# Scheduling of the third degree-count group: an earlier slot and a new PSUM bank, with a conditional recount for irregular graphs among the last groups

A Trainium2 kernel in raw Bass, reviewed for correctness before it was run.

## The reference

~~~python
import numpy as np
import jax
import jax.numpy as jnp
def _softmax(x, axis=-1):
    return jax.nn.softmax(x, axis=axis)
def _gelu(x):
    return jax.nn.gelu(x, approximate=True)
def _silu(x):
    return jax.nn.silu(x)
def _sigmoid(x):
    return jax.nn.sigmoid(x)
def _layernorm(x, axis=-1, eps=1e-05):
    m = jnp.mean(x, axis=axis, keepdims=True)
    v = jnp.var(x, axis=axis, keepdims=True)
    return (x - m) / jnp.sqrt(v + eps)
def _scatter_add(tgt, idx, src, axis=0):
    return tgt.at[idx].add(src)
def _segment_sum(src, seg, n):
    return jax.ops.segment_sum(src, seg, n)
kernel_name = 'mk_gnn_preln_d2_gnn_r8_20d13c'
def setup_inputs(seed: int=0):
    np.random.seed(seed)
    _w = jnp.asarray
    def _rec_inputs():
        import jax
        import jax.numpy as jnp
        _gk = jax.random.key(seed)
        x = -6.985e-05 + 0.9998 * jax.random.normal(jax.random.fold_in(_gk, 1), (1250, 512), jnp.float32)
        src = jax.random.randint(jax.random.fold_in(_gk, 2), (20000,), 0, 1250, jnp.int32)
        dst = jax.random.randint(jax.random.fold_in(_gk, 3), (20000,), 0, 1250, jnp.int32)
        _o = jnp.argsort(dst, stable=True)
        src = src[_o]
        dst = dst[_o]
        return (x, src, dst)
    x, src, dst = _rec_inputs()
    def _L0_gnn_setup():
        import jax, jax.numpy as jnp
        import numpy as np
        B = 32
        MAXN = 256
        HEADS = 8
        DH = 64
        M = 256
        D = 512
        EPS = 1e-05
        KEPS = 1e-06
        def _batchnorm(x, g, b):
            mu = jnp.mean(x, axis=0)
            var = jnp.mean((x - mu) ** 2, axis=0)
            return (x - mu) * jax.lax.rsqrt(var + EPS) * g + b
        def _forward(x, batch, edge_index, norm1_g, norm1_b, norm2_g, norm2_b, W_conv, b_conv, Wq, Wk, Wv, Wo, proj):
            N = x.shape[0]
            E = edge_index.shape[1]
            h = x
            xn = _batchnorm(x, norm1_g, norm1_b)
            msg = xn[edge_index[0]]
            agg = jax.ops.segment_sum(msg, edge_index[1], num_segments=N)
            deg = jax.ops.segment_sum(jnp.ones((E,), x.dtype), edge_index[1], num_segments=N)
            agg = agg / jnp.maximum(deg, 1.0)[:, None]
            conv_out = jax.nn.relu(agg @ W_conv + b_conv)
            counts = jax.ops.segment_sum(jnp.ones((N,), jnp.int32), batch, num_segments=B)
            offsets = jnp.concatenate([jnp.zeros((1,), jnp.int32), jnp.cumsum(counts)[:-1]])
            pos = jnp.arange(N, dtype=jnp.int32) - offsets[batch]
            h_dense = jnp.zeros((B, MAXN, D), x.dtype).at[batch, pos].set(h)
            mask = jnp.zeros((B, MAXN), bool).at[batch, pos].set(True)
            def heads(t, W):
                return (t @ W).reshape(B, MAXN, HEADS, DH).transpose(0, 2, 1, 3)
            q, k, v = (heads(h_dense, Wq), heads(h_dense, Wk), heads(h_dense, Wv))
            scale = DH ** (-0.25)
            def phi(t, is_query):
                t = t * scale
                u = jnp.einsum('bhnd,md->bhnm', t, proj)
                diag = 0.5 * jnp.sum(t * t, axis=-1, keepdims=True)
                if is_query:
                    m_ = jnp.max(u, axis=-1, keepdims=True)
                else:
                    m_ = jnp.max(u, axis=(-2, -1), keepdims=True)
                return jnp.exp(u - diag - jax.lax.stop_gradient(m_)) / np.sqrt(M) + KEPS
            qf = phi(q, True)
            kf = phi(k, False) * mask[:, None, :, None]
            vm = v * mask[:, None, :, None]
            kv = jnp.einsum('bhnm,bhnd->bhmd', kf, vm)
            z = 1.0 / (jnp.einsum('bhnm,bhm->bhn', qf, kf.sum(axis=2)) + KEPS)
            attn = jnp.einsum('bhnm,bhmd->bhnd', qf, kv) * z[..., None]
            attn = attn.transpose(0, 2, 1, 3).reshape(B, MAXN, D) @ Wo
            h_attn = attn[batch, pos]
            return _batchnorm(conv_out + h_attn + h, norm2_g, norm2_b)
        key = jax.random.key(seed)
        ks = jax.random.split(key, 10)
        sizes = 1024 + np.arange(B) * 131 % 1025
        N = int(sizes.sum())
        E = N * 8
        batch = jnp.asarray(np.repeat(np.arange(B), sizes), dtype=jnp.int32)
        edge_index = jax.random.randint(ks[0], (2, E), 0, N, dtype=jnp.int32)
        s = 1.0 / np.sqrt(D)
        return {'x': jax.random.normal(ks[1], (N, D), jnp.float32), 'batch': batch, 'edge_index': edge_index, 'norm1_g': jnp.ones((D,), jnp.float32), 'norm1_b': jnp.zeros((D,), jnp.float32), 'norm2_g': jnp.ones((D,), jnp.float32), 'norm2_b': jnp.zeros((D,), jnp.float32), 'W_conv': jax.random.normal(ks[2], (D, D), jnp.float32) * s, 'b_conv': jnp.zeros((D,), jnp.float32), 'Wq': jax.random.normal(ks[3], (D, D), jnp.float32) * s, 'Wk': jax.random.normal(ks[4], (D, D), jnp.float32) * s, 'Wv': jax.random.normal(ks[5], (D, D), jnp.float32) * s, 'Wo': jax.random.normal(ks[6], (D, D), jnp.float32) * s, 'proj': jax.random.normal(ks[7], (M, DH), jnp.float32)}
    _L0_gnn_all = _L0_gnn_setup()
    _L0_gnn_in = {k: v for k, v in _L0_gnn_all.items() if k in ('norm1_g', 'norm1_b', 'norm2_g', 'norm2_b', 'W_conv', 'b_conv', 'Wq', 'Wk', 'Wv', 'Wo', 'proj')}
    del _L0_gnn_all
    def _L1_gnn_setup():
        import jax, jax.numpy as jnp
        import numpy as np
        BN_EPS = 1e-05
        def batch_norm(h, gamma, beta):
            mu = jnp.mean(h, axis=0)
            var = jnp.var(h, axis=0)
            return (h - mu) * jax.lax.rsqrt(var + BN_EPS) * gamma + beta
        key = jax.random.key(seed)
        ks = jax.random.split(key, 6)
        N, E, dim = (6250, 200000, 512)
        hidden = dim * 2
        x = jax.random.normal(ks[0], (N, dim), dtype=jnp.float32)
        edge_index = jax.random.randint(ks[1], (2, E), 0, N, dtype=jnp.int64)
        s1 = 1.0 / np.sqrt(dim)
        s2 = 1.0 / np.sqrt(hidden)
        return {'x': x, 'edge_index': edge_index, 'eps': jnp.float32(0.0), 'W1': jax.random.uniform(ks[2], (dim, hidden), jnp.float32, -s1, s1), 'b1': jnp.zeros((hidden,), jnp.float32), 'g1': jnp.ones((hidden,), jnp.float32), 'be1': jnp.zeros((hidden,), jnp.float32), 'W2': jax.random.uniform(ks[3], (hidden, dim), jnp.float32, -s2, s2), 'b2': jnp.zeros((dim,), jnp.float32), 'g2': jnp.ones((dim,), jnp.float32), 'be2': jnp.zeros((dim,), jnp.float32)}
    _L1_gnn_all = _L1_gnn_setup()
    _L1_gnn_in = {k: v for k, v in _L1_gnn_all.items() if k in ('eps', 'W1', 'b1', 'g1', 'be1', 'W2', 'b2', 'g2', 'be2')}
    del _L1_gnn_all
    return {'x': x, 'src': src, 'dst': dst, 'L0_gnn_norm1_g': _L0_gnn_in['norm1_g'], 'L0_gnn_norm1_b': _L0_gnn_in['norm1_b'], 'L0_gnn_norm2_g': _L0_gnn_in['norm2_g'], 'L0_gnn_norm2_b': _L0_gnn_in['norm2_b'], 'L0_gnn_W_conv': _L0_gnn_in['W_conv'], 'L0_gnn_b_conv': _L0_gnn_in['b_conv'], 'L0_gnn_Wq': _L0_gnn_in['Wq'], 'L0_gnn_Wk': _L0_gnn_in['Wk'], 'L0_gnn_Wv': _L0_gnn_in['Wv'], 'L0_gnn_Wo': _L0_gnn_in['Wo'], 'L0_gnn_proj': _L0_gnn_in['proj'], 'L1_gnn_eps': _L1_gnn_in['eps'], 'L1_gnn_W1': _L1_gnn_in['W1'], 'L1_gnn_b1': _L1_gnn_in['b1'], 'L1_gnn_g1': _L1_gnn_in['g1'], 'L1_gnn_be1': _L1_gnn_in['be1'], 'L1_gnn_W2': _L1_gnn_in['W2'], 'L1_gnn_b2': _L1_gnn_in['b2'], 'L1_gnn_g2': _L1_gnn_in['g2'], 'L1_gnn_be2': _L1_gnn_in['be2']}
def reference(x, src, dst, L0_gnn_norm1_g, L0_gnn_norm1_b, L0_gnn_norm2_g, L0_gnn_norm2_b, L0_gnn_W_conv, L0_gnn_b_conv, L0_gnn_Wq, L0_gnn_Wk, L0_gnn_Wv, L0_gnn_Wo, L0_gnn_proj, L1_gnn_eps, L1_gnn_W1, L1_gnn_b1, L1_gnn_g1, L1_gnn_be1, L1_gnn_W2, L1_gnn_b2, L1_gnn_g2, L1_gnn_be2):
    import jax
    import jax.numpy as jnp
    def _L0_gnn_ref(x, batch, edge_index, norm1_g, norm1_b, norm2_g, norm2_b, W_conv, b_conv, Wq, Wk, Wv, Wo, proj):
        import jax, jax.numpy as jnp
        import numpy as np
        B = 32
        MAXN = 256
        HEADS = 8
        DH = 64
        M = 256
        D = 512
        EPS = 1e-05
        KEPS = 1e-06
        def _batchnorm(x, g, b):
            mu = jnp.mean(x, axis=0)
            var = jnp.mean((x - mu) ** 2, axis=0)
            return (x - mu) * jax.lax.rsqrt(var + EPS) * g + b
        def _forward(x, batch, edge_index, norm1_g, norm1_b, norm2_g, norm2_b, W_conv, b_conv, Wq, Wk, Wv, Wo, proj):
            N = x.shape[0]
            E = edge_index.shape[1]
            h = x
            xn = _batchnorm(x, norm1_g, norm1_b)
            msg = xn[edge_index[0]]
            agg = jax.ops.segment_sum(msg, edge_index[1], num_segments=N)
            deg = jax.ops.segment_sum(jnp.ones((E,), x.dtype), edge_index[1], num_segments=N)
            agg = agg / jnp.maximum(deg, 1.0)[:, None]
            conv_out = jax.nn.relu(agg @ W_conv + b_conv)
            counts = jax.ops.segment_sum(jnp.ones((N,), jnp.int32), batch, num_segments=B)
            offsets = jnp.concatenate([jnp.zeros((1,), jnp.int32), jnp.cumsum(counts)[:-1]])
            pos = jnp.arange(N, dtype=jnp.int32) - offsets[batch]
            h_dense = jnp.zeros((B, MAXN, D), x.dtype).at[batch, pos].set(h)
            mask = jnp.zeros((B, MAXN), bool).at[batch, pos].set(True)
            def heads(t, W):
                return (t @ W).reshape(B, MAXN, HEADS, DH).transpose(0, 2, 1, 3)
            q, k, v = (heads(h_dense, Wq), heads(h_dense, Wk), heads(h_dense, Wv))
            scale = DH ** (-0.25)
            def phi(t, is_query):
                t = t * scale
                u = jnp.einsum('bhnd,md->bhnm', t, proj)
                diag = 0.5 * jnp.sum(t * t, axis=-1, keepdims=True)
                if is_query:
                    m_ = jnp.max(u, axis=-1, keepdims=True)
                else:
                    m_ = jnp.max(u, axis=(-2, -1), keepdims=True)
                return jnp.exp(u - diag - jax.lax.stop_gradient(m_)) / np.sqrt(M) + KEPS
            qf = phi(q, True)
            kf = phi(k, False) * mask[:, None, :, None]
            vm = v * mask[:, None, :, None]
            kv = jnp.einsum('bhnm,bhnd->bhmd', kf, vm)
            z = 1.0 / (jnp.einsum('bhnm,bhm->bhn', qf, kf.sum(axis=2)) + KEPS)
            attn = jnp.einsum('bhnm,bhmd->bhnd', qf, kv) * z[..., None]
            attn = attn.transpose(0, 2, 1, 3).reshape(B, MAXN, D) @ Wo
            h_attn = attn[batch, pos]
            return _batchnorm(conv_out + h_attn + h, norm2_g, norm2_b)
        return _forward(x, batch, edge_index, norm1_g, norm1_b, norm2_g, norm2_b, W_conv, b_conv, Wq, Wk, Wv, Wo, proj)
    def _L1_gnn_ref(x, edge_index, eps, W1, b1, g1, be1, W2, b2, g2, be2):
        import jax, jax.numpy as jnp
        import numpy as np
        BN_EPS = 1e-05
        def batch_norm(h, gamma, beta):
            mu = jnp.mean(h, axis=0)
            var = jnp.var(h, axis=0)
            return (h - mu) * jax.lax.rsqrt(var + BN_EPS) * gamma + beta
        N = x.shape[0]
        src, dst = (edge_index[0], edge_index[1])
        agg = jax.ops.segment_sum(x[src], dst, num_segments=N)
        h = (1.0 + eps) * x + agg
        h = jax.nn.relu(batch_norm(h @ W1 + b1, g1, be1))
        h = h @ W2 + b2
        h = jax.nn.relu(batch_norm(h, g2, be2))
        return x + h
    edge_index = jnp.stack([src, dst])
    batch0 = jnp.zeros((1250,), jnp.int32)
    h = jnp.maximum(_layernorm(x, axis=-1), 0.0)
    x = x + _L0_gnn_ref(h, batch0, edge_index, L0_gnn_norm1_g, L0_gnn_norm1_b, L0_gnn_norm2_g, L0_gnn_norm2_b, L0_gnn_W_conv, L0_gnn_b_conv, L0_gnn_Wq, L0_gnn_Wk, L0_gnn_Wv, L0_gnn_Wo, L0_gnn_proj)
    h = jnp.maximum(_layernorm(x, axis=-1), 0.0)
    x = x + _L1_gnn_ref(h, edge_index, L1_gnn_eps, L1_gnn_W1, L1_gnn_b1, L1_gnn_g1, L1_gnn_be1, L1_gnn_W2, L1_gnn_b2, L1_gnn_g2, L1_gnn_be2)
    return x
_drawn_inputs = setup_inputs
def setup_inputs(seed=0):
    import zlib
    import numpy as np
    out = dict(_drawn_inputs(seed))
    spreads = {'L0_gnn_norm1_g': (1.0, 0.2),
     'L0_gnn_norm1_b': (0.0, 0.1),
     'L0_gnn_norm2_g': (1.0, 0.2),
     'L0_gnn_norm2_b': (0.0, 0.1),
     'L0_gnn_b_conv': (0.0, 0.1),
     'L1_gnn_b1': (0.0, 2.0),
     'L1_gnn_g1': (1.0, 0.2),
     'L1_gnn_be1': (0.0, 0.394),
     'L1_gnn_b2': (0.0, 2.0),
     'L1_gnn_g2': (1.0, 0.2),
     'L1_gnn_be2': (0.0, 0.307)}
    factors = {'L0_gnn_Wq': 29.768,
     'L0_gnn_Wk': 3.614,
     'L0_gnn_Wv': 29.464,
     'L0_gnn_Wo': 29.856,
     'L0_gnn_proj': 32.568}
    for name, (base, spread) in spreads.items():
        noise = np.random.default_rng([zlib.crc32(name.encode()), seed]).standard_normal(out[name].shape)
        drawn = base * np.exp(spread * noise) if base else spread * noise
        out[name] = jnp.asarray(drawn.astype(out[name].dtype))
    for name, factor in factors.items():
        out[name] = (out[name] * factor).astype(out[name].dtype)
    return out
~~~

## The kernel before

This version passed the check below.

Parts that the change does not touch are left out, as marked.

~~~python
from contextlib import ExitStack
import concourse.bass as bass
from concourse import mybir
F32 = mybir.dt.float32
F32R = mybir.dt.float32r
F16 = mybir.dt.float16
F8 = mybir.dt.float8e4
I32 = mybir.dt.int32
U8 = mybir.dt.uint8
ALU = mybir.AluOpType
ACT = mybir.ActivationFunctionType
AX = mybir.AxisListType
P = 128
KIB = 1024
N, D, HID, E = 1250, 512, 1024, 20000
HEADS, DH, M, MAXN = 8, 64, 256, 256
LN_EPS = BN_EPS = 1e-5
KEPS = 1e-6
T = 10
L = N // T
FB = D // P
HB = HID // P
EROW = E // L
GRAN = 32
GPR = EROW // GRAN
REACH = 8
WIDE = (GPR - 1 + REACH) * GRAN
W = 50
NW = N // W
LANE = 10
LANES = N // LANE
LPW = W // LANE
CPL = T * LANE
CODES = LPW * CPL
CHUNKS = REACH * GRAN // P
JOBS = LPW * CHUNKS
FAR = 2
PAD_DST = 2000
TILE_BASE = 1500
COLS = [(0, 450), (450, 400), (850, 400)]
NC = len(COLS)
Y_TILES = [(0, 1), (1, 2), (2, 4), (4, 6), (6, 8), (8, 10)]
Y_PIECES = [(a * L, b * L) for a, b in Y_TILES]
Y_OF = [next(j for j, (a, b) in enumerate(Y_TILES) if a <= i < b) for i in range(T)]
TILE_SHIFT, TILE_MUL = 17, 1049
assert all(d * TILE_MUL >> TILE_SHIFT == d // L for d in range(N))
assert L * T == N and W * NW == N and LANE * LANES == N and CODES <= 512 and EROW * L == E and GPR * GRAN == EROW
assert JOBS * CPL == FAR * CODES and PAD_DST >= N + LANE and LANES == L
PARAMS = [("n1g", FB), ("n1b", FB), ("n2g", FB), ("n2b", FB), ("bc", FB),
          ("b1", HB), ("g1", HB), ("be1", HB), ("b2", FB), ("g2", FB), ("be2", FB)]
NPAR = sum(n for _, n in PARAMS)
PAR0 = {}
for _n, _k in PARAMS:
    PAR0[_n] = sum(k for _, k in PARAMS[:len(PAR0)])
SLOTS = [s.split() for s in (
    "hT0 hT1 hT2 K0", "K1", "hT3 hT4 PT Q0", "hT5 hT6 N1 Q1 hT7", "hT8 N0 hT9 UK0", "P", "FR UQ0 V0", "MX0 V1", "QT0",
    "G0 UK1", "KV0 UQ1 G1", "O0 G2", "G3 MX1", "QT1 G4", "KV1 UK2 G5", "O1 UQ2 G6", "G7",
    "MX2 G8", "QT2 G9", "KV2 UK3 D0", "O2 UQ3 A00 A10", "MX3 A20", "QT3 A30 F1", "KV3 D1 A01",
    "O3 A11", "TA0 TA1 A21 WO0 WO1")]
SQ_AT, SPLIT_AT, H_AT, EDGES_OF_AT = 4, 7, 7, 18
SPARE = {"start": 18, "chosen": 7, "hT0": 3, "hT1": 2, "hT2": 3}
ROWS_AFTER = {0: (4,), 1: (5, 6), 2: (7,), 3: (8, 9)}
LONE_FROM = 8
COUNT_BANK = [t % 2 if t < LONE_FROM else 0 for t in range(NW)]
COUNT_PREV = [max((u for u in range(t) if COUNT_BANK[u] == COUNT_BANK[t]), default=None) for t in range(NW)]
LAST_IN_1 = max(t for t in range(NW) if COUNT_BANK[t])
assert len(SLOTS) == NW + 1
LAST = "A31 F2 D2 A02 A12 A22 A32 A33".split()
LAST_COLS = {"A32": (850, 300), "A33": (1150, 100)}
def unit_cols(name):
    return LAST_COLS.get(name, COLS[min(int(name[2]), NC - 1)])
A1_FIRST = [(f, c) for f in (0, 1) for c in range(NC)]
A1_REST = [(f, c) for c in range(NC) for f in (2, 3)]
FIRST_TILES = 2
PAIR_BANKS = {f"UK{g}": (2, 3) for g in range(4)} | {f"{u}{g}": (4, 5) for g in range(4) for u in ("UQ", "QT")}
LONE_BANKS = {name: bank for bank, names in enumerate((
    "", "G1 G3 G5 G7 G9 A00 A20 A01 A21", "K0 N1 D1 TA0", "K1 F1 TA1", "PT Q1 WO0", "Q0 N0 WO1",
    "hT0 hT2 hT4 hT6 hT8 P MX0 MX1 MX2 MX3 KV0 KV1 KV2 KV3 O0 O1 O2 O3",
    "hT1 hT3 hT5 hT7 hT9 FR V0 V1 G0 G2 G4 G6 G8 D0 A10 A30 A11"))
    for name in names.split()}
LAST_BANKS = (6, 4, 0, 1, 2, 3, 7, 5)
assert len(LAST_BANKS) == len(LAST)
def plan_banks():
    place, used = {}, [0] * 8
    def take(name, bank):
        place[name] = (bank, used[bank])
        used[bank] += 1
    take("chosen1", 2)
    take("chosen0", 4)
    take("firsts", 3)
    for slot in SLOTS:
        for name in slot:
            if name in PAIR_BANKS:
                for bank in PAIR_BANKS[name]:
                    take(f"{name}.{bank % 2}", bank)
            elif name in LONE_BANKS:
                take(name, LONE_BANKS[name])
    for name, bank in zip(LAST, LAST_BANKS):
        take(name, bank)
    for n, (f, c) in enumerate(A1_FIRST):
        take(f"B{f}{c}", n)
# ... lines 102 to 125 left out
RAW = [name for slot in SLOTS for name in slot if name[0] == "A"]
OUT_TILES = [(0, 4), (4, 8), (8, 10)]
END_TILES = [(0, 2), (2, 4), (4, 6), (6, 8), (8, 10)]
END_ORDER, END_BANKS, END_DVE = (1, 0, 3, 2, 4), (7, 0, 1, 2, 6), (1, 3)
# ... lines 130 to 133 left out
PLACE = plan_banks()
class Own:
    def __init__(self, eng, sem):
        self.eng, self.sem, self.n = eng, sem, 0
    def mark(self, ins):
        self.n += 1
        ins.then_inc(self.sem, 1)
        return self.n
    def after(self, n):
        self.eng.wait_ge(self.sem, n)
    def step(self, ins):
        self.after(self.mark(ins))
def gnn_kernel(nc, x, src, dst, params, eps, w_conv, wq, wk, wv, wo, proj, w1, w2, out):
    with ExitStack() as ctx:
        sems = {}
        def sem(name):
            if name not in sems:
                sems[name] = ctx.enter_context(nc.semaphore(name))
            return sems[name]
        def place(name, shape, dt, kib):
            pad = nc.sbuf_tensor(name + "_at", [P, int(kib * KIB)], U8)
            pad.__enter__()
            it = nc.sbuf_tensor(name, shape, dt)
# ... lines 157 to 209 left out
        AT = place("AT", [L, T, N], F16, 8)
# ... lines 211 to 216 left out
        S = place("S", [P, 2, JOBS, P], F16, 116.75)
# ... lines 218 to 238 left out
        HR = T
# ... lines 240 to 283 left out
        banks = [ctx.enter_context(nc.psum_tensor(f"bank{i}", [P, 512], F32)) for i in range(8)]
        full = [sem(f"full{i}") for i in range(8)]
        free = [sem(f"free{i}") for i in range(8)]
        def open_group(eng, name):
            bank, turn = PLACE[name]
            if turn:
                eng.wait_ge(free[bank], turn)
            return banks[bank]
        def close_group(ins, name):
            ins.then_inc(full[PLACE[name][0]], 1)
        def read_group(eng, name):
            bank, turn = PLACE[name]
            eng.wait_ge(full[bank], turn + 1)
            return banks[bank]
        def free_group(ins, name):
            ins.then_inc(free[PLACE[name][0]], 1)
        def counts_of(t):
            return banks[COUNT_BANK[t]][0:L, 0:CODES].rearrange("p (d a) -> p a d", a=T)
# ... lines 302 to 315 left out
        EDGE_LOADS = ((0, 112, WIDE), (112, L - 114, WIDE), (L - 2, 1, 2 * EROW), (L - 1, 1, EROW))
        def w_t(w):
            return w.rearrange("(k p) n -> p k n", p=P)
        ROWS = (slice(0, 112), slice(112, L))
# ... lines 320 to 333 left out
        NCONST = 10
        block = ctx.enter_context(nc.Block())
        @block.sync
        def _(sp):
# ... lines 338 to 353 left out
            sp.dma_start(wC[:], w_t(w_conv)).then_inc(sem("d_wC"), 16)
            sp.wait_ge(full[PLACE["K1"][0]], PLACE["K1"][1] + 1)
            sp.dma_start(wB[:], w_t(wv)).then_inc(sem("d_wB"), 16)
            sp.wait_ge(full[PLACE["Q1"][0]], PLACE["Q1"][1] + 1)
            sp.dma_start(wA[:], w_t(wo)).then_inc(sem("d_wA"), 16)
            sp.wait_ge(full[PLACE["V1"][0]], PLACE["V1"][1] + 1)
            sp.dma_start(w1_s[1][:], w_t(w1)[:, 2:4, :]).then_inc(sem("d_w11"), 16)
            sp.wait_ge(sem("s_wcl"), 1)
            sp.wait_ge(full[PLACE["G0"][0]], PLACE["G0"][1] + 1)
            sp.dma_start(w1_s[0][:], w_t(w1)[:, 0:2, :]).then_inc(sem("d_w10"), 16)
            sp.wait_ge(sem("s_win"), NW)
            for half in range(2):
                sp.dma_start(w2_s[half][:], w_t(w2)[:, 4 * half:4 * half + 4, :]).then_inc(sem(f"d_w2{half}"), 16)
            sp.wait_ge(full[PLACE["WO1"][0]], PLACE["WO1"][1] + 1)
            sp.wait_ge(sem("s_w1l"), 2)
            for half in range(2):
# ... lines 370 to 379 left out
        def _(pool):
            own = Own(pool, sem("own_pool"))
            pool.memset(ones16[:], 1.0).then_inc(sem("s_ones"), 1)
            pool.iota(lane_from[:], [[LANE, LANES]], base=0, channel_multiplier=0,
                      allow_small_or_imprecise_dtypes=True).then_inc(sem("s_from"), 1)
# ... lines 385 to 423 left out
            own.step(pool.tensor_scalar(wcol[:, 1:2], wcol[:, 0:1], 1e-30, None, ALU.add))
            pool.tensor_tensor(wscale[:], wcol[:, 1:2], minus_half[:, 0:1], ALU.pow).then_inc(sem("s_wscale"), 1)
            pool.wait_ge(sem("s_mv1"), 1)
            batch_scales(0, FB, pcol("n1g", 0, FB), pcol("n1b", 0, FB), sem("s_bn1"))
# ... lines 428 to 431 left out
            def normed(i):
                if i == 2:
                    pool.wait_ge(full[PLACE["G0"][0]], PLACE["G0"][1] + 1)
                if i >= 3:
                    pool.wait_ge(sem("s_hns"), i - 2)
                s, b = (bn_s, bn_t) if i else (bn_0[:, 0, :], bn_0[:, 1, :])
                pool.wait_ge(free[PLACE[f"hT{i}"][0]], PLACE[f"hT{i}"][1] + 1)
                for f in range(FB):
                    ins = pool.tensor_scalar(hn[:, i % 2, f, :], hT[:, f, i * L:(i + 1) * L], s[:, f:f + 1], b[:, f:f + 1],
# ... lines 441 to 493 left out
        def _(act):
# ... lines 495 to 511 left out
            SCALE = float(DH) ** -0.25
            def attention(name):
# ... lines 514 to 532 left out
                elif name[:2] == "MX":
                    g = int(name[2])
                    act.wait_ge(sem("s_nbk"), g + 1)
                    if g == 0:
                        act.wait_ge(full[PLACE["hT9"][0]], PLACE["hT9"][1] + 1)
                    if g >= 2:
                        act.wait_ge(full[PLACE[f"KV{g - 2}"][0]], PLACE[f"KV{g - 2}"][1] + 1)
                    for j, h in enumerate(heads_of(name)):
                        ps = read_group(act, f"UK{g}.{j}")
# ... lines 542 to 549 left out
                elif name[:2] == "UQ":
                    g = int(name[2])
                    if g:
                        act.wait_ge(full[PLACE[f"QT{g - 1}.1"][0]], PLACE[f"QT{g - 1}.1"][1] + 1)
                    else:
                        act.wait_ge(full[PLACE["hT5"][0]], PLACE["hT5"][1] + 1)
                    for j, h in enumerate(heads_of(name)):
                        act.wait_ge(sem("s_nbq"), h + 1)
# ... lines 558 to 568 left out
                elif name[:2] == "QT":
                    g = int(name[2])
                    if g:
                        act.wait_ge(full[PLACE[f"O{g - 1}"][0]], PLACE[f"O{g - 1}"][1] + 1)
                    for j in range(2):
                        ps = read_group(act, f"{name}.{j}")
# ... lines 575 to 584 left out
            def conv_weights_high():
                act.wait_ge(sem("s_wscale"), 1)
                act.activation(wC_hi[:], wC[:], ACT.Identity, scale=wscale[:, 0:1]).then_inc(sem("s_wch"), 1)
            def weight_squares(layer, half):
                raw_w, junk = ((w1_s, sq1), (w2_s, sq2))[layer]
# ... lines 590 to 614 left out
            rows(3)
            attention("K0")
            def counts_out(name):
                c = int(name[-1])
                c0, w = COLS[c]
                ps = read_group(act, name)
                if name[0] == "D":
                    free_group(copy(rdb[:, c0:c0 + w], ps[:, 0:w]), name)
                else:
                    n = RAW.index(name)
                    if n >= 2:
                        act.wait_ge(sem("s_raw"), n - 1)
                    free_group(copy(raw[:, n % 2, 0:w], ps[:, 0:w]), name)
            def late(name):
                return name[:2] in ("UQ", "MX")
            for t in range(len(SLOTS)):
                for name in [n for n in SLOTS[t] if not late(n)] if t else ():
                    if name == "FR":
                        ps = read_group(act, name)
                        copy(wcol[:, 0:1], ps[:, 0:1], 1.0 / D).then_inc(sem("s_fr"), 1)
                        act.wait_ge(sem("s_fr"), 1)
                        act.sem_inc(free[PLACE[name][0]], 1)
                    elif name == "F1":
                        weight_mean(0)
                    elif name[0] == "G":
                        conv_high(int(name[1]))
                    elif name[0] in "AD":
                        counts_out(name)
                    else:
                        attention(name)
                for i in ROWS_AFTER.get(t, ()):
                    rows(i)
                if t == SQ_AT:
                    conv_weights()
                if t < NW:
                    act.wait_ge(sem("s_win"), t + 1)
                    copy(at_of(AT, t), counts_of(t)).then_inc(sem("s_at"), 1)
                if "FR" in SLOTS[t]:
                    conv_weights_high()
                if t in SQ1_AT:
                    if t == SQ1_AT[0]:
                        act.wait_ge(full[PLACE["UQ3.1"][0]], PLACE["UQ3.1"][1] + 1)
                    weight_squares(0, SQ1_AT.index(t))
                if t in HIGH1_AT:
                    weight_high(0, HIGH1_AT.index(t))
                for name in SLOTS[t]:
                    if late(name):
                        attention(name)
            act.wait_ge(sem("s_win"), NW)
            act.wait_ge(full[PLACE["O3"][0]], PLACE["O3"][1] + 1)
            for half in range(2):
                weight_squares(1, half)
# ... lines 667 to 687 left out
            for i in range(T):
                act.wait_ge(sem("s_rsb"), i + 1)
                if i >= 3:
                    act.wait_ge(sem("s_x1h"), i - 2)
                    act.wait_ge(sem("s_hlb"), i - 2)
                    act.wait_ge(full[7], PLACE[f"g{i - 3}"][1] + 1)
                def normed_rows(o, columns, done):
                    act.activation(o[:, columns], x1[:, i, columns], ACT.Relu,
# ... lines 696 to 747 left out
            def u_norm(f):
                act.wait_ge(sem("s_bnu"), f + 1)
                if f >= 2:
                    act.wait_ge(full[PLACE[f"out{f - 2}2"][0]], PLACE[f"out{f - 2}2"][1] + 1)
                if f == FB - 1:
                    for ci in range(NC):
                        bank, turn = PLACE[f"U{f}{ci}"]
                        act.wait_ge(free[bank], turn + 1)
                for j, (t0, t1) in enumerate(out_tiles(f)):
                    if f == FB - 1 and j in END_DVE:
# ... lines 758 to 772 left out
        def _(dve):
# ... lines 774 to 793 left out
            own.step(dve.tensor_tensor(fall[:], edge[:, 0, 0:EROW], edge[:, 0, 1:EROW + 1], ALU.is_gt))
            dve.tensor_reduce(falls[:], fall[:], AX.X, ALU.max).then_inc(sem("s_falls"), 1)
            def twice(a):
                return a.unsqueeze(2).broadcast_to([P, CHUNKS * LANES, 2])
# ... lines 798 to 801 left out
            own.step(dve.scalar_tensor_tensor(code2[:], twice(ps), float(T), twice(tile16[:]), ALU.mult, ALU.add))
            dve.wait_ge(free[PLACE["chosen1"][0]], PLACE["chosen1"][1] + 1)
            def local_destinations():
                free_group(dve.tensor_scalar(dst2[:], twice(ps), float(TILE_BASE // T), None, ALU.add), "chosen0")
            def edges_of_destinations():
                dve.wait_ge(free[PLACE["chosen0"][0]], PLACE["chosen0"][1] + 1)
                for (c0, w), ones in zip(COLS, edges_of):
                    h0, h1 = c0 // LANE, (c0 + w) // LANE
                    shape = [P, h1 - h0, LANE // 2, 2]
                    for c in range(CHUNKS):
                        dve.tensor_tensor(ones[:, c, :].rearrange("p (h q d) -> p h q d", q=LANE // 2, d=2),
                                          pairs(iota_code[:, 0:LANE]).unsqueeze(1).broadcast_to(shape),
                                          dst2[:].rearrange("p (h c) d -> p c h d", c=CHUNKS)[:, c, h0:h1]
                                          .unsqueeze(2).broadcast_to(shape),
                                          ALU.is_equal).then_inc(sem("s_edges_of"), 1)
            def irregular_flag():
                ps = read_group(dve, "firsts")
# ... lines 819 to 840 left out
            def attention(name):
                if name == "P":
                    ps = read_group(dve, name)
                    free_group(dve.tensor_copy(diag[:], ps[:, 0:32].rearrange("p (a n h) -> p a h n", a=2, n=2)), name)
                    dve.wait_ge(free[PLACE[name][0]], PLACE[name][1] + 1)
                elif name[:2] == "UK":
                    for j, h in enumerate(heads_of(name)):
                        ps = read_group(dve, f"{name}.{j}")
                        own.mark(dve.tensor_reduce(kmax1[:, h:h + 1], ps[:], AX.X, ALU.max))
                    own.after(own.n)
                    dve.sem_inc(sem("s_kmax"), 1)
                elif name[:2] == "MX":
                    g = int(name[2])
                    ps = read_group(dve, name)
                    own.step(dve.tensor_reduce(kmaxall[:, 2 * g:2 * g + 2],
                                               ps[:, 0:2 * P].rearrange("p (h k) -> p h k", h=2), AX.X, ALU.max))
                    dve.sem_inc(free[PLACE[name][0]], 1)
                    dve.scalar_tensor_tensor(nbk[:, 2 * g:2 * g + 2, :], diag[:, 1, 2 * g:2 * g + 2, :], -1.0,
                                             kmaxall[:, 2 * g:2 * g + 2].unsqueeze(2).broadcast_to([P, 2, 2]),
                                             ALU.mult, ALU.subtract).then_inc(sem("s_nbk"), 1)
                elif name[:2] == "UQ":
                    for j, h in enumerate(heads_of(name)):
                        ps = read_group(dve, f"{name}.{j}")
                        own.step(dve.tensor_reduce(qmax[:, h, :], ps[:].rearrange("p (n m) -> p n m", n=2), AX.X, ALU.max))
                        dve.scalar_tensor_tensor(nbq[:, h, :], diag[:, 0, h, :], -1.0, qmax[:, h, :],
                                                 ALU.mult, ALU.subtract).then_inc(sem("s_nbq"), 1)
                elif name[0] == "O":
                    g = int(name[1])
                    ps = read_group(dve, name)[:, 0:4 * (DH + 1)].rearrange("p (h n d) -> p h n d", h=2, n=2)
                    z = zden[:, :, :].rearrange("p a (h n) -> p a h n", h=2)
                    own.step(dve.tensor_scalar(z[:, 0], ps[:, :, :, DH], KEPS, None, ALU.add))
                    own.step(dve.reciprocal(z[:, 1], z[:, 0]))
                    for h in range(2):
                        o = attn[:, :, (2 * g + h) * DH:(2 * g + h + 1) * DH]
                        zz = zden[:, 1, 2 * h:2 * h + 2].unsqueeze(2).broadcast_to([P, 2, DH])
                        ins = dve.tensor_tensor(o, ps[:, h, :, 0:DH], zz, ALU.mult)
                    free_group(ins, name)
                elif name[0] == "D":
                    c0, w = COLS[int(name[1])]
                    dve.wait_ge(sem("s_bn1"), 1)
                    d = rdb[:, c0:c0 + w]
                    if name in LAST:
                        ps = read_group(dve, name)[:, 0:w]
                    else:
                        dve.wait_ge(free[PLACE[name][0]], PLACE[name][1] + 1)
                        ps = d
                    own.step(dve.tensor_scalar(d, ps, 1.0, wscale[:, 0:1], ALU.max, ALU.mult))
                    n_deg[0] = own.mark(dve.reciprocal(d, d))
                    if name in LAST:
                        dve.sem_inc(free[PLACE[name][0]], 1)
                elif name[:2] == "WO":
                    g = 2 * int(name[2])
                    ps = read_group(dve, name)[:].rearrange("p (f n) -> p f n", f=2)
                    own.step(dve.tensor_copy(att255[:, g:g + 2], ps[:, :, MAXN - 1]))
                    for f in (g, g + 1):
                        dve.scalar_tensor_tensor(hT[:, f, 0:MAXN], ps[:, f - g, :], pcol("bc", f),
                                                 hT[:, f, 0:MAXN], ALU.add, ALU.add)
                        ins = own.mark(dve.tensor_scalar(hT[:, f, MAXN:], hT[:, f, MAXN:], att255[:, f:f + 1],
                                                   pcol("bc", f), ALU.add, ALU.add))
                    own.after(own.n)
                    dve.sem_inc(free[PLACE[name][0]], 1)
            n_deg = [0]
            def weight_low(layer, half):
                dve.wait_ge(sem(f"s_w{layer + 1}h"), half + 1)
                lo, hi, raw_w = ((w1_lo, w1_hi, w1_s), (w2_lo, w2_hi, w2_s))[layer]
                k = raw_w[half].shape[1]
                ks = slice(k * half, k * half + k)
                dve.scalar_tensor_tensor(lo[:, ks, :], raw_w[half][:], scale_w[layer][:, 0:1], hi[:, ks, :],
                                         ALU.mult, ALU.subtract).then_inc(sem(f"s_w{layer + 1}l"), 1)
            def aggregate_terms():
                bound, inv, one_eps, scaled = (agg_terms[:, k:k + 1] for k in range(4))
                dve.wait_ge(sem("d_par"), 64)
                own.step(dve.tensor_scalar(one_eps, eps_col[:], 1.0, None, ALU.add))
                own.step(dve.scalar_tensor_tensor(bound, one_eps, -1.0, one_eps, ALU.mult, ALU.max))
                own.step(dve.tensor_scalar(bound, bound, 1.0, 32.0, ALU.max, ALU.mult))
                own.step(dve.reciprocal(inv, bound))
                own.step(dve.tensor_tensor(scaled, one_eps, inv, ALU.mult))
                dve.sem_inc(sem("s_agg_terms"), 1)
            def undo_terms():
                for layer in range(2):
                    dve.wait_ge(sem(f"s_scale_w{layer}"), 1)
                    own.mark(dve.reciprocal(undo_w[layer][:, 0:1], scale_w[layer][:, 0:1]))
                own.after(own.n)
                own.mark(dve.tensor_tensor(undo_w[0][:, 0:1], undo_w[0][:, 0:1], agg_terms[:, 0:1], ALU.mult))
                own.step(dve.tensor_tensor(undo_w[1][:, 1:2], undo_w[1][:, 0:1], undo_w[1][:, 0:1], ALU.mult))
# ... lines 926 to 928 left out
            def tile_stats(i):
                dve.wait_ge(free[PLACE[f"hT{i}"][0]], PLACE[f"hT{i}"][1] + 1)
                for f in range(FB):
                    own.mark(dve.bn_stats(st_1[:, f, i, :], hT[:, f, i * L:(i + 1) * L]))
            def normed_parts(i):
                dve.wait_ge(sem("s_hn"), i + 1)
                if i >= 3:
                    dve.wait_ge(full[PLACE[f"G{i - 2}"][0]], PLACE[f"G{i - 2}"][1] + 1)
                own.step(dve.tensor_copy(hn_hi[:, i % 2], hn[:, i % 2]))
                dve.tensor_tensor(hn_lo[:, i % 2], hn[:, i % 2], hn_hi[:, i % 2], ALU.subtract).then_inc(sem("s_hns"), 1)
# ... lines 939 to 946 left out
            def low_counts(t):
                with dve.If_lt(none_r, flag_r):
                    dve.wait_ge(sem("s_at"), t + 1)
                    dve.tensor_tensor(at_of(ATlo, t), counts_of(t), at_of(AT, t), ALU.subtract, saturate=False)\
                       .then_inc(sem(f"s_lo{t % 2}"), 1)
# ... lines 952 to 979 left out
            def mean_rows(name):
# ... lines 981 to 987 left out
                if name in RAW:
                    dve.wait_ge(free[PLACE[name][0]], PLACE[name][1] + 1)
                    dve.tensor_tensor(tmp, raw[:, RAW.index(name) % 2, 0:w], rdb[:, c0:c0 + w], ALU.mult)\
                       .then_inc(sem("s_raw"), 1)
                    dve.wait_ge(sem("s_raw"), RAW.index(name) + 1)
                else:
                    ps = read_group(dve, name)
                    free_group(dve.tensor_tensor(tmp, ps[:, 0:w], rdb[:, c0:c0 + w], ALU.mult), name)
                    dve.wait_ge(free[PLACE[name][0]], PLACE[name][1] + 1)
                own.mark(dve.scalar_tensor_tensor(hT[:, f, c0:c0 + w], tmp, neg_bc[:, f:f + 1], hT[:, f, c0:c0 + w],
                                                  ALU.max, ALU.add))
# ... lines 999 to 1091 left out
            for i in range(T):
# ... lines 1093 to 1103 left out
                if 0 < i <= FIRST_TILES:
                    first_low(i - 1)
                dve.wait_ge(free[PLACE[f"x{i}"][0]], PLACE[f"x{i}"][1] + 1)
                own.step(dve.bn_stats(st_row[:, i % 2, :], x1[:, i, :]))
                own.step(dve.bn_aggr(mv_row[:, i, :], st_row[:, i % 2, :]))
# ... lines 1109 to 1117 left out
            for k, (f, ci) in enumerate(A1_FIRST + A1_REST):
                c0, w = COLS[ci]
                if k == 0:
                    dve.wait_ge(free[7], PLACE["g9"][1] + 1)
                ps = read_group(dve, f"B{f}{ci}")
                if k >= 4:
# ... lines 1124 to 1128 left out
            def z_stats(b, ci):
                c0, w = COLS[ci]
                bank, turn = PLACE[f"Z{b}{ci}"]
                dve.wait_ge(free[bank], turn + 1)
                own.mark(feature_stats(b, ci, zr[:, b % 2, c0:c0 + w]))
            def z_high(b):
# ... lines 1135 to 1167 left out
            for f in range(FB):
                for ci in range(NC):
                    c0, w = COLS[ci]
                    bank, turn = PLACE[f"U{f}{ci}"]
                    if f < FB - 1:
                        dve.wait_ge(free[bank], turn + 1)
                        own.mark(feature_stats(f, ci, ur[:, f % 2, c0:c0 + w]))
                    else:
# ... lines 1176 to 1192 left out
            f = FB - 1
            dve.wait_ge(full[PLACE[f"out{f - 2}2"][0]], PLACE[f"out{f - 2}2"][1] + 1)
            for ci in range(NC):
                bank, turn = PLACE[f"U{f}{ci}"]
                dve.wait_ge(free[bank], turn + 1)
            for j in END_DVE:
                t0, t1 = END_TILES[j]
# ... lines 1200 to 1203 left out
        def _(pe):
# ... lines 1205 to 1246 left out
            def aggregate(kind, blocks, ci):
                c0, w = unit_cols(f"{kind}{blocks[0]}{ci}")
                groups = []
                for f in blocks:
                    ps, fs = open_group(pe, f"{kind}{f}{ci}"), slice(f * P, (f + 1) * P)
                    groups.append((ps[:, 0:w],
                                   [(h[:, k, fs], AT[:, k, c0:c0 + w]) for k in range(T) for h in (hh, hl)],
                                   [(h[:, k, fs], ATlo[:, k, c0:c0 + w]) for k in range(T) for h in (hh, hl)]))
                for f, ins in zip(blocks, accumulate(groups)):
                    close_group(ins, f"{kind}{f}{ci}")
            hT_ready = [False]
            def released(name):
                bank, turn = PLACE[name]
                pe.wait_ge(free[bank], turn + 1)
            def low_done(windows):
                pe.wait_ge(sem("s_lo0"), (windows + 1) // 2)
                pe.wait_ge(sem("s_lo1"), windows // 2)
            def attention(name):
                if name == "FR":
                    pe.wait_ge(sem("s_ssq"), 1)
                    close_group(mm(open_group(pe, name)[:, 0:1], ssq[:].broadcast_to([P, P]), ones32[:], True, True), name)
                    return
                if name in ("F1", "F2"):
                    layer = int(name[1]) - 1
                    pe.wait_ge(sem(f"s_ssq_w{layer}"), 2)
                    ps = open_group(pe, name)[:, 0:1]
                    for half in range(2):
                        ins = mm(ps, ssq_w[layer][:, half:half + 1].broadcast_to([P, P]), ones32[:], half == 0, half == 1)
                    close_group(ins, name)
                    return
                if name[0] == "G":
                    i = int(name[1])
                    if i == 0:
                        pe.wait_ge(sem("s_hn"), 1)
                    else:
                        pe.wait_ge(sem("s_wcl"), 1)
                        pe.wait_ge(sem("s_hns"), i)
                    if i == 1:
                        pe.wait_ge(sem("s_at"), LAST_IN_1 + 1)
                        pe.wait_ge(sem(f"s_lo{LAST_IN_1 % 2}"), LAST_IN_1 // 2 + 1)
                    ps = open_group(pe, name)
                    n = 0
                    if i == 0:
                        for k in range(FB):
                            ins = mm(ps[0:L, :], hn[:, 0, k, :], wC[:, k, :], k == 0, k == FB - 1)
                    for k in range(FB if i else 0):
                        for h, w in ((hn_hi, wC_hi), (hn_hi, wC_lo), (hn_lo, wC_hi)):
                            ins = mm(ps[0:L, :], h[:, i % 2, k, :], w[:, k, :], n == 0, n == 3 * FB - 1)
                            n += 1
                    close_group(ins, name)
                    return
                if name[0] == "A":
                    f, ci = int(name[1]), int(name[2])
                    if f == 0:
                        windows = -(-sum(unit_cols(name)) // W)
                        pe.wait_ge(sem("s_at"), windows)
                        low_done(windows)
                        released("G9")
                    aggregate("A", (f,), ci)
                    return
                if name[:2] == "hT":
                    turn_rows(int(name[2]), hring, HR, "s_h", name)
                    return
                if name[0] in "VQK" and name[:2] not in ("KV", "QT") and not hT_ready[0]:
                    for i in range(3):
                        released(f"hT{i}")
                    hT_ready[0] = True
                if name == "PT":
                    pe.wait_ge(sem("d_par"), 64)
                    ps = open_group(pe, name)
                    for a in range(2):
                        pe.transpose(ps[:, a * P:(a + 1) * P], proj_d[:, a, :], ident[:])
                    ins = pe.transpose(ps[:, M:M + NPAR], par_r[:], ident[0:NPAR, 0:NPAR])
                elif name[0] == "V":
                    nt = int(name[1])
                    pe.wait_ge(sem("d_wB"), 32)
                    ps = open_group(pe, name)
                    for k in range(FB):
                        ins = mm(ps[:], hT[:, k, nt * P:(nt + 1) * P], wB[:, k, :], k == 0, k == FB - 1)
                elif name in ("Q0", "Q1", "K0", "K1"):
                    w, d, n = (wA, "d_wA", 16) if name[0] == "Q" else (wB, "d_wB", 16)
                    pe.wait_ge(sem(d), n)
                    ps = open_group(pe, name)
                    for j in range(2):
                        f = 2 * int(name[1]) + j
                        for k in range(FB):
                            ins = mm(ps[:, j * MAXN:(j + 1) * MAXN], w[:, k, f * P:(f + 1) * P], hT[:, k, 0:MAXN],
                                     k == 0, k == FB - 1)
                elif name[0] == "D":
                    c0, w = COLS[int(name[1])]
                    windows = -(-(c0 + w) // W)
                    pe.wait_ge(sem("s_at"), windows)
                    low_done(windows)
                    if name == "D0":
                        released("P")
                    pe.wait_ge(sem("s_edges_of"), CHUNKS * (int(name[1]) + 1))
                    ps = open_group(pe, name)
                    with pe.If_lt(none_r, flag_r):
                        for a in (AT, ATlo):
                            for k in range(T):
                                ins = mm(ps[:, 0:w], ones16[0:L, :], a[:, k, c0:c0 + w], a is AT and k == 0, a is ATlo and k == T - 1)
                        close_group(ins, name)
                    with pe.Else():
                        for c in range(CHUNKS):
                            ins = mm(ps[:, 0:w], ones16[:], edges_of[int(name[1])][:, c, :], c == 0, c == CHUNKS - 1)
                        close_group(ins, name)
                    pe.end_ifs()
                    return
                elif name[0] == "N":
                    a = int(name[1])
                    for half in range(2):
                        released(f"{'QK'[a]}{half}")
                    ps = open_group(pe, name)
                    for f in range(FB):
                        rows = slice(f * P // FB, (f + 1) * P // FB)
                        ins = mm(ps[rows, 0:MAXN], head_sel[:], sq[:, a, f, :], True, True)
                elif name == "P":
                    released("N0")
                    released("N1")
                    ps = open_group(pe, name)
                    for a in range(2):
                        for n in range(2):
# ... lines 1369 to 1460 left out
            for t in range(NW):
# ... lines 1462 to 1470 left out
                if u is not None:
                    pe.wait_ge(sem("s_at"), u + 1)
                    pe.wait_ge(sem(f"s_lo{u % 2}"), u // 2 + 1)
                ps = banks[COUNT_BANK[t]]
# ... lines 1475 to 1477 left out
                with pe.If_lt(none_r, flag_r):
# ... lines 1479 to 1481 left out
                    with pe.Fori(0, EROW // FAR):
# ... lines 1483 to 1486 left out
                        ins.then_inc(sem("s_grp"), 1)
                    mm(ps[:, 0:1], ones16[0:L, :], zeros16[0:L, 0:1], False, True).then_inc(sem("s_win"), 1)
                with pe.Else():
                    pe.sem_inc(sem("s_grp"), 1)
# ... lines 1491 to 1602 left out
def kernel(**inputs):
# ... lines 1604 to 1620 left out
    args = {k: nc.dram_tensor(k, a.shape, _mybir.dt.from_np(a.dtype), kind="ExternalInput").ap()
            for k, a in arrays.items()}
    o = nc.dram_tensor("out", (N, D), _mybir.dt.float32, kind="ExternalOutput").ap()
# ... lines 1624 to 1627 left out
~~~

## The change

The in-degree of columns 850 to 1249 was computed near the end, as `D2` in `LAST`, because its general form needs every window of `AT`. For a regular graph the one-hot matrices `edges_of[2]` already give those counts, so `D2` moves up to slot 21. There the tensor engine sums the one-hots, the scalar engine copies the sums into `rdb`, and the vector engine turns them into reciprocals off the critical tail. For an irregular graph a new group `DX2` stays in `LAST` and recounts from `AT` and `ATlo` under the runtime flag.

~~~diff
--- before.py
+++ after.py
@@ -54,9 +54,9 @@
     PAR0[_n] = sum(k for _, k in PARAMS[:len(PAR0)])
 SLOTS = [s.split() for s in (
     "hT0 hT1 hT2 K0", "K1", "hT3 hT4 PT Q0", "hT5 hT6 N1 Q1 hT7", "hT8 N0 hT9 UK0", "P", "FR UQ0 V0", "MX0 V1", "QT0",
     "G0 UK1", "KV0 UQ1 G1", "O0 G2", "G3 MX1", "QT1 G4", "KV1 UK2 G5", "O1 UQ2 G6", "G7",
-    "MX2 G8", "QT2 G9", "KV2 UK3 D0", "O2 UQ3 A00 A10", "MX3 A20", "QT3 A30 F1", "KV3 D1 A01",
+    "MX2 G8", "QT2 G9", "KV2 UK3 D0", "O2 UQ3 A00 A10", "MX3 D2 A20", "QT3 A30 F1", "KV3 D1 A01",
     "O3 A11", "TA0 TA1 A21 WO0 WO1")]
 SQ_AT, SPLIT_AT, H_AT, EDGES_OF_AT = 4, 7, 7, 18
 SPARE = {"start": 18, "chosen": 7, "hT0": 3, "hT1": 2, "hT2": 3}
 ROWS_AFTER = {0: (4,), 1: (5, 6), 2: (7,), 3: (8, 9)}
@@ -64,18 +64,18 @@
 COUNT_BANK = [t % 2 if t < LONE_FROM else 0 for t in range(NW)]
 COUNT_PREV = [max((u for u in range(t) if COUNT_BANK[u] == COUNT_BANK[t]), default=None) for t in range(NW)]
 LAST_IN_1 = max(t for t in range(NW) if COUNT_BANK[t])
 assert len(SLOTS) == NW + 1
-LAST = "A31 F2 D2 A02 A12 A22 A32 A33".split()
+LAST = "A31 F2 DX2 A02 A12 A22 A32 A33".split()
 LAST_COLS = {"A32": (850, 300), "A33": (1150, 100)}
 def unit_cols(name):
     return LAST_COLS.get(name, COLS[min(int(name[2]), NC - 1)])
 A1_FIRST = [(f, c) for f in (0, 1) for c in range(NC)]
 A1_REST = [(f, c) for c in range(NC) for f in (2, 3)]
 FIRST_TILES = 2
 PAIR_BANKS = {f"UK{g}": (2, 3) for g in range(4)} | {f"{u}{g}": (4, 5) for g in range(4) for u in ("UQ", "QT")}
 LONE_BANKS = {name: bank for bank, names in enumerate((
-    "", "G1 G3 G5 G7 G9 A00 A20 A01 A21", "K0 N1 D1 TA0", "K1 F1 TA1", "PT Q1 WO0", "Q0 N0 WO1",
+    "", "G1 G3 G5 G7 G9 A00 A20 A01 A21", "K0 N1 D1 TA0", "K1 D2 F1 TA1", "PT Q1 WO0", "Q0 N0 WO1",
     "hT0 hT2 hT4 hT6 hT8 P MX0 MX1 MX2 MX3 KV0 KV1 KV2 KV3 O0 O1 O2 O3",
     "hT1 hT3 hT5 hT7 hT9 FR V0 V1 G0 G2 G4 G6 G8 D0 A10 A30 A11"))
     for name in names.split()}
 LAST_BANKS = (6, 4, 0, 1, 2, 3, 7, 5)
@@ -637,9 +637,9 @@
                     elif name == "F1":
                         weight_mean(0)
                     elif name[0] == "G":
                         conv_high(int(name[1]))
-                    elif name[0] in "AD":
+                    elif name[0] in "AD" and name[:2] != "DX":
                         counts_out(name)
                     else:
                         attention(name)
                 for i in ROWS_AFTER.get(t, ()):
@@ -874,21 +874,27 @@
                         o = attn[:, :, (2 * g + h) * DH:(2 * g + h + 1) * DH]
                         zz = zden[:, 1, 2 * h:2 * h + 2].unsqueeze(2).broadcast_to([P, 2, DH])
                         ins = dve.tensor_tensor(o, ps[:, h, :, 0:DH], zz, ALU.mult)
                     free_group(ins, name)
+                elif name[:2] == "DX":
+                    c0, w = COLS[int(name[2])]
+                    d = rdb[:, c0:c0 + w]
+                    own.after(n_deg[0])
+                    ps = read_group(dve, name)[:, 0:w]
+                    with dve.If_lt(none_r, flag_r):
+                        far.step(dve.tensor_scalar(d, ps, 1.0, wscale[:, 0:1], ALU.max, ALU.mult))
+                        far.step(dve.reciprocal(d, d))
+                        dve.sem_inc(free[PLACE[name][0]], 1)
+                    with dve.Else():
+                        dve.sem_inc(free[PLACE[name][0]], 1)
+                    dve.end_ifs()
                 elif name[0] == "D":
                     c0, w = COLS[int(name[1])]
                     dve.wait_ge(sem("s_bn1"), 1)
                     d = rdb[:, c0:c0 + w]
-                    if name in LAST:
-                        ps = read_group(dve, name)[:, 0:w]
-                    else:
-                        dve.wait_ge(free[PLACE[name][0]], PLACE[name][1] + 1)
-                        ps = d
-                    own.step(dve.tensor_scalar(d, ps, 1.0, wscale[:, 0:1], ALU.max, ALU.mult))
+                    dve.wait_ge(free[PLACE[name][0]], PLACE[name][1] + 1)
+                    own.step(dve.tensor_scalar(d, d, 1.0, wscale[:, 0:1], ALU.max, ALU.mult))
                     n_deg[0] = own.mark(dve.reciprocal(d, d))
-                    if name in LAST:
-                        dve.sem_inc(free[PLACE[name][0]], 1)
                 elif name[:2] == "WO":
                     g = 2 * int(name[2])
                     ps = read_group(dve, name)[:].rearrange("p (f n) -> p f n", f=2)
                     own.step(dve.tensor_copy(att255[:, g:g + 2], ps[:, :, MAXN - 1]))
@@ -1273,8 +1279,23 @@
                     for half in range(2):
                         ins = mm(ps, ssq_w[layer][:, half:half + 1].broadcast_to([P, P]), ones32[:], half == 0, half == 1)
                     close_group(ins, name)
                     return
+                if name[:2] == "DX":
+                    c0, w = COLS[int(name[2])]
+                    windows = -(-(c0 + w) // W)
+                    pe.wait_ge(sem("s_at"), windows)
+                    low_done(windows)
+                    ps = open_group(pe, name)
+                    with pe.If_lt(none_r, flag_r):
+                        for a in (AT, ATlo):
+                            for k in range(T):
+                                ins = mm(ps[:, 0:w], ones16[0:L, :], a[:, k, c0:c0 + w], a is AT and k == 0, a is ATlo and k == T - 1)
+                        close_group(ins, name)
+                    with pe.Else():
+                        pe.sem_inc(full[PLACE[name][0]], 1)
+                    pe.end_ifs()
+                    return
                 if name[0] == "G":
                     i = int(name[1])
                     if i == 0:
                         pe.wait_ge(sem("s_hn"), 1)
@@ -1334,13 +1355,19 @@
                                      k == 0, k == FB - 1)
                 elif name[0] == "D":
                     c0, w = COLS[int(name[1])]
                     windows = -(-(c0 + w) // W)
+                    pe.wait_ge(sem("s_edges_of"), CHUNKS * (int(name[1]) + 1))
+                    if name == "D2":
+                        ps = open_group(pe, name)
+                        for c in range(CHUNKS):
+                            ins = mm(ps[:, 0:w], ones16[:], edges_of[2][:, c, :], c == 0, c == CHUNKS - 1)
+                        close_group(ins, name)
+                        return
                     pe.wait_ge(sem("s_at"), windows)
                     low_done(windows)
                     if name == "D0":
                         released("P")
-                    pe.wait_ge(sem("s_edges_of"), CHUNKS * (int(name[1]) + 1))
                     ps = open_group(pe, name)
                     with pe.If_lt(none_r, flag_r):
                         for a in (AT, ATlo):
                             for k in range(T):
~~~

## The check

The check is the build for the chip, then a run in the instruction-level simulator with its race detector on. The run must end, and the outputs must be finite and agree with the reference within bounds. The ways it can end:

A. it passes
B. a data race: two accesses to the same memory (SBUF, PSUM or DRAM) that nothing orders, a PSUM bank conflict among them
C. a semaphore race: a wait that different increments can meet, or an increment or clear that is not ordered with a wait and can change what the wait sees
D. deadlock or hang: instructions wait on each other for ever, whether the build finds the cycle, the simulator stops, or the run times out
E. NaN or inf turns up in an output or on the way
F. wrong values: finite, but they differ from the reference by more than the check allows
G. a read of memory that was never written or still holds another tile's data, or an access out of bounds
H. the build refuses the kernel: no space, an operand or instruction that the hardware rules do not allow, or a check of the builder such as low-precision accumulation
I. the chip stops the program with an error

## The review, before the run

**Bank 3 and the order of the scalar engine: the main risk.** `D2` is entered in bank 3: `"K1 D2 F1 TA1"`. `plan_banks` hands out turns in slot order. Bank 3 therefore holds `firsts` (0), `K1` (1), `UK0.1` (2), `UK1.1` (3), `UK2.1` (4), `UK3.1` (5), `D2` (6), `F1` (7) and `TA1` (8).

On the tensor engine `open_group(pe, "D2")` waits for `free[3] >= 6`. The sixth release is that of `UK3.1`.

Who releases `UK3.1`? The vector engine's `UK` branch only reduces into `kmax1` and raises `s_kmax`. Its `MX` branch increments `free[PLACE[name][0]]` for the MX group, which is bank 6. The last reader of `UK3.1` is the scalar engine's `MX` branch: `ps = read_group(act, f"UK{g}.{j}")`, after `act.wait_ge(sem("s_nbk"), g + 1)`. The release line itself is left out, but it cannot come before that read.

When does the scalar engine run `MX3`? Slot 21 is now `"MX3 D2 A20"`. The loop first takes `[n for n in SLOTS[t] if not late(n)]`, and `late` is true for `UQ` and `MX`. So its order in slot 21 is `D2`, `A20`, the window copy, and only then `MX3`, whatever the order in the string.

`counts_out("D2")` begins with `read_group(act, name)`, which waits for `full[3] >= 7`.

The cycle has two engines:
- The scalar engine holds at `full[3] >= 7`, which only the tensor engine's `D2` can supply.
- The tensor engine's `D2` holds at `free[3] >= 6`, which only the scalar engine's later `MX3` can supply.

The vector engine can finish its part of `MX3`, then holds at `free[3] >= 7` in its `D` branch. Nothing here depends on data or timing, since `D2` runs unconditionally in slot 21.

The earlier occupants avoided this. `F1`, the previous successor of `UK3.1`, is in slot 22, after the late part of slot 21. `D1` follows `UK3.0` in bank 2, in slot 23. `UK1`, `UK2` and `UK3` each come at least two slots after the MX that releases their banks. `A20` shares slot 21 but uses bank 1, whose previous group is `A00`.

**`s_edges_of`.** `D2` waits for `CHUNKS * 3 = 6`. `edges_of_destinations` increments once per chunk for three column groups, which is 6, at `EDGES_OF_AT = 18`. Safe.

**`DX2` semaphores.** On the tensor engine both branches raise `full[0]` once, through `close_group` or `pe.sem_inc`. On the vector engine both branches raise `free[0]` once. `DX2` takes over the position and bank 0 of the old `D2` in `LAST`. Safe.

**`rdb` ordering.** The scalar engine writes columns 850 to 1249 and raises `free[3]`. The vector engine waits for that, then works in place. `DX2` waits `own.after(n_deg[0])` before it overwrites, and its two steps use the separate counter `far`. `far` is not defined in the visible lines; if it did not exist, the build would stop with a name error. Its use suggests an existing owner for conditional code.

**Dispatch.** The tensor engine tests `DX` before the generic `D` branch, and so does the vector engine. `int(name[2])` gives 2 for `DX2`. Safe.

**Numerics and shapes.** One-hot sums are exact. The width is 400, within one bank, and `start` is set on the first chunk. The flag branch keeps the old general count. Safe.

**Least trust:** `D2` in slot 21 on bank 3, against the late `MX3` on the scalar engine.

A 3%, B 1%, C 1%, D 90%, E 0.5%, F 1%, G 0.5%, H 3%, I 0%.

Forecast: D.

## The result

The version deadlocked.

~~~text
DeadlockException: Deadlock detected!
simulate(): machine quiescent with 26 timeline(s) still parked — deadlock:
  core 0 I-2458: parked on SemWait { wait: SyncWait { sync_type: semaphore, id: 111, ant_name: Some("free3"), wait_mode: sem_ge_imm, wait_value: Some(7), wait_reg: None }, receive_overhead_ns: 7 }
  core 0 I-2460: parked on DeviceAcquire { device: Engine { engine: DVE, component: WAIT_STAGE }, role: OTHER, parts: DeviceParts { mask: 65535, mode: 0 } }
  core 0 I-2462: parked on DeviceAcquire { device: Engine { engine: DVE, component: WAIT_STAGE }, role: OTHER, parts: DeviceParts { mask: 65535, mode: 0 } }
  core 0 I-272: parked on SemWait { wait: SyncWait { sync_type: semaphore, id: 154, ant_name: Some("s_mean_w0"), wait_mode: sem_ge_imm, wait_value: Some(1), wait_reg: None }, receive_overhead_ns: 35 }
  core 0 I-274: parked on DeviceAcquire { device: Engine { engine: Pool, component: WAIT_STAGE }, role: OTHER, parts: DeviceParts { mask: 65535, mode: 0 } }
  core 0 I-276: parked on DeviceAcquire { device: Engine { engine: Pool, component: WAIT_STAGE }, role: OTHER, parts: DeviceParts { mask: 65535, mode: 0 } }
  core 0 I-278: parked on DeviceAcquire { device: Engine { engine: Pool, component: WAIT_STAGE }, role: OTHER, parts: DeviceParts { mask: 65535, mode: 0 } }
  core 0 I-280: parked on DeviceAcquire { device: Engine { engine: Pool, component: WAIT_STAGE }, role: OTHER, parts: DeviceParts { mask: 65535, mode: 0 } }
  core 0 I-282: parked on DeviceAcquire { device: Engine { engine: Pool, component: WAIT_STAGE }, role: OTHER, parts: DeviceParts { mask: 65535, mode: 0 } }
  core 0 I-284: parked on DeviceAcquire { device: Engine { engine: Pool, component: WAIT_STAGE }, role: OTHER, parts: DeviceParts { mask: 65535, mode: 0 } }
  core 0 I-286: parked on DeviceAcquire { device: Engine { engine: Pool, component: WAIT_STAGE }, role: OTHER, parts: DeviceParts { mask: 65535, mode: 0 } }
  core 0 I-288: parked on DeviceAcquire { device: Engine { engine: Pool, component: WAIT_STAGE }, role: OTHER, parts: DeviceParts { mask: 65535, mode: 0 } }
  core 0 I-296: parked on DeviceAcquire { device: Engine { engine: Pool, component: ISSUE_QUEUE }, role: OTHER, parts: DeviceParts { mask: 65535, mode: 0 } }
  core 0 I-4549: parked on DeviceAcquire { device: Engine { engine: PE, component: WAIT_STAGE }, role: OTHER, parts: DeviceParts { mask: 65535, mode: 0 } }
  core 0 I-4549: parked on SemWait { wait: SyncWait { sync_type: semaphore, id: 111, ant_name: Some("free3"), wait_mode: sem_ge_imm, w
~~~

## The repair

A later version passed the same check. Against the failing version:

~~~diff
--- before.py
+++ after.py
@@ -68,21 +68,21 @@
 LAST = "A31 F2 DX2 A02 A12 A22 A32 A33".split()
 LAST_COLS = {"A32": (850, 300), "A33": (1150, 100)}
 def unit_cols(name):
     return LAST_COLS.get(name, COLS[min(int(name[2]), NC - 1)])
 A1_FIRST = [(f, c) for f in (0, 1) for c in range(NC)]
 A1_REST = [(f, c) for c in range(NC) for f in (2, 3)]
 FIRST_TILES = 2
 PAIR_BANKS = {f"UK{g}": (2, 3) for g in range(4)} | {f"{u}{g}": (4, 5) for g in range(4) for u in ("UQ", "QT")}
 LONE_BANKS = {name: bank for bank, names in enumerate((
-    "", "G1 G3 G5 G7 G9 A00 A20 A01 A21", "K0 N1 D1 TA0", "K1 D2 F1 TA1", "PT Q1 WO0", "Q0 N0 WO1",
+    "", "G1 G3 G5 G7 G9 A00 A20 A01 A21", "K0 N1 D1 TA0", "K1 F1 TA1", "PT Q1 WO0", "Q0 N0 WO1",
     "hT0 hT2 hT4 hT6 hT8 P MX0 MX1 MX2 MX3 KV0 KV1 KV2 KV3 O0 O1 O2 O3",
-    "hT1 hT3 hT5 hT7 hT9 FR V0 V1 G0 G2 G4 G6 G8 D0 A10 A30 A11"))
+    "hT1 hT3 hT5 hT7 hT9 FR V0 V1 G0 G2 G4 G6 G8 D0 A10 D2 A30 A11"))
     for name in names.split()}
 LAST_BANKS = (6, 4, 0, 1, 2, 3, 7, 5)
 assert len(LAST_BANKS) == len(LAST)
 def plan_banks():
     place, used = {}, [0] * 8
     def take(name, bank):
         place[name] = (bank, used[bank])
         used[bank] += 1
     take("chosen1", 2)
~~~

## Why

**What the change did.** It entered `D2` in slot 21, `"MX3 D2 A20"`, and gave it bank 3, `"K1 D2 F1 TA1"`. `plan_banks` takes bank 3 in this order: `firsts` (turn 0), `K1` (1), `UK0.1` (2), `UK1.1` (3), `UK2.1` (4), `UK3.1` (5), `D2` (6). `D2` therefore inherits its bank from `UK3.1`.

**Scalar engine, in code order.** For each slot after the first the loop first runs `for name in [n for n in SLOTS[t] if not late(n)]`. The window copy comes after it, and the second loop over `SLOTS[t]`, under `if late(name)`, comes last. `late` is true for `UQ` and `MX`. In slot 21 the order is thus `D2`, `A20`, the window copy, `MX3`. That `MX3` is written first in the string changes nothing on this engine.

`counts_out("D2")` starts with `read_group(act, name)`, which waits for `full[3]` to reach 7. The read of `UK3.1` is in the `MX` branch, `ps = read_group(act, f"UK{g}.{j}")`, and so comes after that wait.

**Tensor engine, in code order.** `UK3` is filled in slot 19 and `D2` comes in slot 21. `open_group(pe, "D2")` waits for `free[3]` to reach 6, and the sixth release is the one for `UK3.1`. Only after that wait do the matmuls run and `close_group` raise `full[3]` to 7.

**The cycle.** The scalar engine's `D2` stands before its `MX3` and waits for the tensor engine's `D2`. The tensor engine's `D2` waits for the release of `UK3.1`, which the scalar engine's `MX3` has to supply. Neither wait depends on data.

**The tool's message.** I-2458 waits for `free3` at 7. This is the vector engine's `D` branch, `dve.wait_ge(free[PLACE[name][0]], PLACE[name][1] + 1)`, with turn 6; the lines after it show later instructions queued behind the DVE's wait stage. I-4549, a PE instruction, is parked on `free3` too, but its value is cut off; by the count above it is 6. I-272 waits for `s_mean_w0`. Its name fits `weight_mean(0)`, which the scalar engine calls for `F1` in slot 22 and never reaches, so this waiter is a consequence.

**The repair.** `D2` is taken out of the bank 3 list and put into the bank 7 list. The two lines are one move, and nothing else in the repair changes. Bank 7 now holds `A10` (slot 20, turn 14), `D2` (slot 21, turn 15) and `A30` (slot 22, turn 16). The tensor engine's `D2` waits for the release of `A10`. The scalar engine gives that release in `counts_out("A10")` in slot 20, ahead of its own `D2`. `A30` then follows the release of `D2`, which lies one slot earlier. Bank 3 goes from `UK3.1` to `F1` again, and `F1` in slot 22 comes after the late part of slot 21.

This removes the cycle itself; no wait is weakened. The slot strings, `DX2` and the early count from `edges_of[2]` stay as they were, and the later version passes with them. By themselves, without bank 3, they were not the fault.

**Not settled.** The scalar engine's parked line is not in the printed part of the message. The line that releases `UK3.1` is among the omitted ones; it is inferred from the read in the `MX` branch. The tensor engine's walk through the slot strings is omitted too; that it takes them in slot order is inferred from the turns that `plan_banks` hands out. Keeping bank 3 and moving `D2` to slot 22 ahead of `F1` would break the cycle by the same argument (not run).

## On a chip

The kernel would hang on a chip as well: the waits are plain semaphore waits in each engine's own stream, and no instruction that could satisfy them can start. This rests on the code's order and on the Trainium skill's "Debugging Trainium Hangs", which names an unsatisfiable set of semaphore waits as a cause of kernel hangs.

## The review in hindsight

The review was right on the letter and the cause. The deciding step was to list the turns of bank 3 in slot order, find that `UK3.1` precedes `D2`, and then ask where the scalar engine lets go of `UK3.1`. It did not take the string `"MX3 D2 A20"` as the execution order but read `late`, which puts `MX3` after `D2` on that engine.

It also predicted that the vector engine would hold at `free[3] >= 7`, and the message shows that value. The doubt about `far` was properly left small; the build got through. The release of `UK3.1` lay in omitted lines, and the review said so and argued from the read that must precede it. No real flaw shows.

## What to carry to other kernels

When a group moves to another slot or bank in a hand-synchronised kernel, list the new bank's occupants in turn order and find the engine and position at which the previous occupant is released. If the engine that releases it must first wait for the new group, the two wait for each other for ever. A slot's text order is not each engine's order: here one engine defers some names to the end of the slot, so the check has to follow each engine's own loop.
